# A change to a kernel

A Trainium2 kernel in raw Bass. Each change is traced through the code before it is run; then its result is given, and at the end why.

## The inputs

From the reference program:

~~~python
kernel_name = 'mk_decoder_preln_d1_seqx_r8_14d6cb'
~~~

The reference program's inputs, by name, type and shape:

~~~text
x: float32 [8, 128, 256]
ctx_2048: float32 [8, 128, 256]
L0_attn_W_dq: float32 [256, 128]
L0_attn_W_uq: float32 [128, 224]
L0_attn_W_qr: float32 [128, 32]
L0_attn_W_dkv: float32 [256, 170]
L0_attn_W_ukv: float32 [170, 480]
L0_attn_W_kr: float32 [256, 32]
L0_attn_W_o: float32 [256, 256]
L0_attn_q_ln_w: float32 [128]
L0_attn_q_ln_b: float32 [128]
L0_attn_kv_ln_w: float32 [170]
L0_attn_kv_ln_b: float32 [170]
L0_xattn_Wh: float32 [2, 128, 128]
L0_xattn_wg_w: float32 [256, 256]
L0_xattn_wo_w: float32 [256, 256]
L0_xattn_gn_gamma: float32 [256]
L0_xattn_gn_beta: float32 [256]
L0_ffn_gate_w: float32 [16, 256]
L0_ffn_w_gate_up: float32 [16, 256, 352]
L0_ffn_w_down: float32 [16, 176, 256]
L0_ffn_shared_gate_up: float32 [256, 704]
L0_ffn_shared_down: float32 [352, 256]
~~~

## The kernel

This version passes the check below. Parts that the changes do not touch are left out, as marked.

~~~python
import numpy as np
import concourse.bass as bass
from concourse import mybir
from contextlib import ExitStack
T = 128
B = 8
D = 256
KD = D // 128
H, DH = 16, 16
HN = 14
NOPE = HN * DH
ROPE = (H - HN) * DH
QP = D // 2
KP = 2 * D // 3
KPH = KP // 2
MW = QP + KP + 2 * ROPE
QW = D + ROPE
CH = 4
NC = H // CH
# ... lines 20 to 22 left out
I = 176
# ... lines 24 to 28 left out
LN_EPS, GN_EPS = 1e-5, 1e-3
# ... lines 30 to 35 left out
C_ID, C_ROPE, C_HEAD, C_DECAY = 0, 128, 128 + 4 * DH, 128 + 4 * DH + 8
# ... lines 37 to 73 left out
def decoder_layer(nc, x, x_t, ctx_in, table, table_b, table_r, w_m, w_q, w_kv, w_out, ln_q, ln_kv, wh, wh_t, wg, wo, gn,
# ... lines 75 to 78 left out
    with ctx:
        def sb(name, shape, dt=f32):
            return ctx.enter_context(nc.sbuf_tensor(name, shape, dt))
        def sem(name):
            return ctx.enter_context(nc.semaphore(name))
        ffn_in = nc.dram_tensor("ffn_in", [B * T, D], f32).ap()
        expert_out = nc.dram_tensor("expert_out", [DUMMY + BLOCKS * T, D], f32).ap()
        tab = sb("tab", [128, C_N])
        wm_s = sb("wm_s", [128, KD, MW])
        idf = tab[:, C_ID:C_ID + 128]
        tabr = wm_s[:].rearrange("p k n -> p (k n)")[:, 0:R_N]
# ... lines 90 to 96 stand in the diff
        lnq_s = sb("lnq_s", [128, 2])
        lnkv_s = sb("lnkv_s", [KPH, 2, 2])
        wh_s = sb("wh_s", [128, XH, HD])
        wg_s = sb("wg_s", [128, KD, D])
        wo_s = sb("wo_s", [128, KD, D])
        gn_s = sb("gn_s", [128, KD, 2])
        gate_s = sb("gate_s", [128, KD, 32])
        gu_s = sb("gu_s", [128, KD, E, 2 * I])
        dn_s = sb("dn_s", [IH, 2, E, D])
        sgu_s = sb("sgu_s", [128, KD, 2 * SI])
        x_s = sb("x_s", [128, B, D])
# ... lines 108 to 115 left out
        lat = sb("lat", [128, 2, QP + KP])
        cqT = sb("cqT", [128, 2, T])
        ckvT = sb("ckvT", [KPH, 2, 2, T])
        qk = sb("qk", [128, 2, 2 * D])
# ... lines 120 to 124 left out
        prT = sb("prT", [128, PR, CH, T])
        rden = sb("rden", [128, 2, H])
        den = sb("den", [128, 2, H])
        oT = sb("oT", [128, 2, KD, T])
        xb = sb("xb", [128, 2, D])
        bxT = sb("bxT", [128, 2, KD, T])
        cT = qx_s[:].rearrange("p b k t -> p (b k t)")[:, 0:B * D].rearrange("p (h b t) -> p h b t", h=XH, b=B)
        wht_s, whm_s = bxT[:, 0], bxT[:, 1]
        xTr = gu_s[:, 1, E // 2:, :].rearrange("p e n -> p (e n)")[:, 0:KD * B * T].rearrange(
            "p (k b t) -> p k b t", k=KD, b=B)
# ... lines 135 to 140 stand in the diff
        agp = sb("agp", [128, 2, 2, 2, 2])
# ... lines 142 to 149 stand in the diff
        NX = 3
        XPARTS = [(0, 1), (1, 2), (2, 8)]
        ld_x = [sem(f"ld_x{i}") for i in range(NX)]
        (ld_table, ld_table_b, ld_w_m, ld_w_q, ld_w_kv, ld_ln, ld_w_out, ld_ctx0, ld_ctx1, ld_wh, ld_wh_t,
         ld_wg_wo, ld_gate, ld_shared, ld_gate_up, ld_down) = [sem(n) for n in (
            "ld_table ld_table_b ld_w_m ld_w_q ld_w_kv ld_ln ld_w_out ld_ctx0 ld_ctx1 ld_wh ld_wh_t ld_wg_wo ld_gate "
            "ld_shared ld_gate_up ld_down").split()]
        ld_table_r, ld_identity, ld_x_t = sem("ld_table_r"), sem("ld_identity"), [sem(f"ld_x_t{i}") for i in range(2)]
        ld_decay = sem("ld_decay")
        pe_w_mean, dve_centred, dve_latents = sem("pe_w_mean"), sem("dve_centred"), sem("dve_latents")
        dve_block_hot, act_block_numbers, pool_block_numbers = sem("dve_block_hot"), sem("act_block_numbers"), sem("pool_block_numbers")
        set_ones, set_pool, set_mean = sem("set_ones"), sem("set_pool"), sem("set_mean")
        (pe_latents, pe_latents_T, pe_keys_values, pe_queries, pe_qk_T, pe_scores, pe_probs_T,
         pe_weighed, pe_rden_T, pe_attn_out, pe_x1_T, pe_cross_scores) = [sem(n) for n in (
            "pe_latents pe_latents_T pe_keys_values pe_queries pe_qk_T pe_scores pe_probs_T pe_weighed "
            "pe_rden_T pe_attn_out pe_x1_T pe_cross_scores").split()]
        pe_gates, dve_gates, act_last_gates = sem("pe_gates"), sem("dve_gates"), sem("act_last_gates")
        pe_wh_square, pe_ctx_keys, pe_ctx_values = sem("pe_wh_square"), sem("pe_ctx_keys"), sem("pe_ctx_values")
        chain = sem("chain")
        (dve_x_var, dve_queries, dve_qk_T, dve_row_max, dve_x1, dve_x1_var,
         dve_x1_normed, dve_latents_var, dve_latents_normed, dve_attn_normed, dve_rden) = [sem(n) for n in (
            "dve_x_var dve_queries dve_qk_T dve_row_max dve_x1 dve_x1_var dve_x1_normed "
            "dve_latents_var dve_latents_normed dve_attn_normed dve_rden").split()]
        (act_exp, act_keys_values, act_rden_T, act_probs_T, act_x1_T,
# ... lines 174 to 181 stand in the diff
            "dve_decayed pe_mix dve_mix_var pool_mix_rstd dve_mix_normed pe_mix_T act_mix_T pool_gated "
            "pe_cross_out dve_x2_var pool_x2_rstd dve_ffn_in pe_ffn_in_T act_ffn_in_T pe_logits").split()]
        pe_logits_T, act_logits_T = sem("pe_logits_T"), sem("act_logits_T")
        dve_x2, pe_shared_up = sem("dve_x2"), sem("pe_shared_up")
        (dve_logits, act_router_exp, dve_top2, pe_counts, dve_block_experts) = [sem(n) for n in (
            "dve_logits act_router_exp dve_top2 pe_counts dve_block_experts").split()]
        dve_slot_hot, pe_slot_table, dve_rows, dma_ffn_in = [sem(n) for n in "dve_slot_hot pe_slot_table dve_rows dma_ffn_in".split()]
        act_shared_silu, dve_shared_hidden, pe_shared_down, dve_shared_added = [sem(n) for n in (
            "act_shared_silu dve_shared_hidden pe_shared_down dve_shared_added").split()]
        dma_gathered = [sem(f"dma_gathered{i}") for i in range(RB)]
        dma_scattered = [sem(f"dma_scattered{i}") for i in range(RB)]
        (pe_block_T, dve_block_T, pe_expert_up, act_expert_silu, dve_hidden, pe_hidden_T, act_hidden_T,
         pe_expert_down, act_expert_out) = [sem(n) for n in (
            "pe_block_T dve_block_T pe_expert_up act_expert_silu dve_hidden pe_hidden_T act_hidden_T "
            "pe_expert_down act_expert_out").split()]
        dma_token_outputs = [sem(f"dma_token_outputs{i}") for i in range(B)]
        dve_ring = sem("dve_ring")
        dve_first_sum, dve_second_sum, dma_out = sem("dve_first_sum"), sem("dve_second_sum"), sem("dma_out")
# ... lines 200 to 202 left out
            return flat[:, at:at + cols]
        prr = [pr_s[:].rearrange("p r h t -> p (r h t)"), 0]
        ptr = [prT[:].rearrange("p r h t -> p (r h t)"), 0]
        qtr = [qkT[:].rearrange("p r h t -> p (r h t)"), 0]
        qkr = [qk[:].rearrange("p r t -> p (r t)"), 0]
        aT, atmp = sb("aT", [128, XH, T])[:], sb("atmp", [128, XH, T])[:]
        yh = [xh, xb]
        yT = [xT, bxT]
        zT = [oT, prr[0][:, 0:KD * 2 * T].rearrange("p (k b t) -> p k b t", k=KD, b=2)]
        mix_bank = [0, 6, 7, 1]
# ... lines 213 to 219 stand in the diff
        ffn_bank = lambda q: bank[4 if q < PAIRS - 1 else 2]
        xfT = ck_s
        lgx = carve(qtr, B * E + B)
        lg, second_gap = lgx[:, 0:B * E].rearrange("p (t e) -> p t e", t=B), lgx[:, B * E:]
        exx = carve(qtr, B * E + B)
        ex, second_exp = exx[:, 0:B * E].rearrange("p (t e) -> p t e", t=B), exx[:, B * E:]
        rest = carve(qtr, B * E).rearrange("p (t e) -> p t e", t=B)
        s8 = sb("s8", [128, 8, B])
        oh = carve(qtr, 2 * B * E).rearrange("p (k t e) -> p k t e", k=2, t=B)
        lgT = carve(qtr, 2 * B * E)
# ... lines 230 to 263 left out
        def xpart(b):
            return [i for i, (lo, hi) in enumerate(XPARTS) if lo <= b < hi][0]
        block = ctx.enter_context(nc.Block())
        @block.sync
        def _(sp):
            xv = x.rearrange("b p d -> p b d")
            sp.dma_start(wm_s[:], w_m.rearrange("(k p) n -> p k n", p=128)).then_inc(ld_w_m, 16)
            sp.dma_start(x_s[:, 0:1, :], xv[:, 0:1, :]).then_inc(ld_x[0], 16)
# ... lines 272 to 274 left out
            sp.dma_start(x_s[:, 1:2, :], xv[:, 1:2, :]).then_inc(ld_x[1], 16)
# ... lines 276 to 278 left out
            sp.dma_start(x_s[:, 2:8, :], xv[:, 2:8, :]).then_inc(ld_x[2], 16)
# ... lines 280 to 313 left out
            for t in range(B - 2):
                sp.wait_ge(dve_second_sum, t + 1)
                sp.dma_start(out[t, :, :], x_s[:, t, :]).then_inc(dma_out, 16)
            sp.wait_ge(dve_shared_added, PAIRS)
            sp.dma_start(out[B - 2, :, :], x_s[:, B - 2, :]).then_inc(dma_out, 16)
            for r in range(RB):
                sp.wait_ge(dma_scattered[r], 16 * len(range(r, BLOCKS, RB)))
            sp.wait_ge(dma_out, 16 * B)
        @block.gpsimd
        def _(pool):
            nc.gpsimd.memset(halfpow[:], -0.5).then_inc(set_pool, 1)
            nc.gpsimd.memset(v_s[:], 0.0).then_inc(set_pool, 1)
            pool.wait_ge(set_pool, 2)
            def rsqrt(kind, b, ready, done):
                pool.wait_ge(ready, b + 1)
                nc.gpsimd.tensor_tensor(rs[:, kind, b % 2, :], ve[:, kind, b % 2, :], halfpow[:, 0:1],
# ... lines 330 to 336 stand in the diff
                    pool.wait_ge(pe_rden_T, b)
# ... lines 338 to 345 stand in the diff
                if tiles(i + 2):
                    rsqrt_latent(i + 2)
                if tiles(i - 1):
                    rsqrt(LX1, i - 1, dve_x1_var, pool_x1_rstd)
            spread_rden(B - 1)
            rsqrt(LX1, B - 1, dve_x1_var, pool_x1_rstd)
            def rsqrt_pair(kind, q, ready, done):
                pool.wait_ge(ready, q + 1)
                nc.gpsimd.tensor_tensor(rsp[:, kind, q % 2, :], vep[:, kind, q % 2, :], halfpow[:, 0:2], ALU.pow).then_inc(done, 1)
# ... lines 355 to 375 left out
            for k in range(2):
                last = nc.gpsimd.tensor_tensor(num_b[:, 0, k * B:(k + 1) * B, :], num[:, k * B:(k + 1) * B, :],
                                               tabr[:, R_TOK:R_TOK + B].unsqueeze(2).to_broadcast([128, B, BLOCKS]), ALU.mult)
# ... lines 379 to 394 left out
        def _(pe):
            mm, tr = nc.tensor.matmul, nc.tensor.transpose
            def front_project(b):
                pe.wait_ge(ld_x_t[0 if b < 2 else 1], 16)
                if b >= 2:
                    pe.wait_ge(dve_queries, b)
                for k in range(KD):
                    if b == 0:
                        pe.wait_ge(dve_centred, k + 1)
                    last = mm(latent_bank(b)[:, 0:MW], xTr[:, k, b, :], wm_s[:, k, :], start=k == 0, stop=k == KD - 1)
                last.then_inc(pe_latents, 1)
            def weight_mean():
                pe.wait_ge(set_mean, 1)
                pe.wait_ge(ld_w_m, 16)
                for k in range(KD):
                    last = mm(bank[2][:, 0:MW], mean_w[:], wm_s[:, k, :], start=k == 0, stop=k == KD - 1)
                last.then_inc(pe_w_mean, 1)
            def latent_transpose(b):
                pe.wait_ge(dve_latents_normed, b + 1)
                tr(latent_bank(b)[:, 0:T], lat[:, b % 2, 0:QP], idf)
                for k in range(2):
                    last = tr(latent_bank(b)[0:KPH, (k + 1) * T:(k + 2) * T],
# ... lines 417 to 435 stand in the diff
                pe.wait_ge(act_keys_values, b + 1)
                if b == 1:
                    pe.wait_ge(act_ctx_keys, 4)
                if b == 2:
                    pe.wait_ge(act_ctx_values, 4)
                for k in range(4):
                    last = tr(qk_bank(b)[:, k * T:(k + 1) * T], qk[:, b % 2, k * 128:(k + 1) * 128], idf)
                last.then_inc(pe_qk_T, 1)
# ... lines 444 to 449 stand in the diff
                pe.wait_ge(dve_qk_T, b + 1)
                for g in range(2):
                    for r in range(NC):
                        rows = slice(32 * r, 32 * r + 32)
                        last = mm(score_bank(r)[:, g * 2 * T:(g + 1) * 2 * T].rearrange("p (h k) -> p h k", h=2),
                                  qkT[rows, b % 2, g, :], kbd[rows, b % 2, g, :, :], start=False, stop=g == 1,
                                  skip_group_check=True)
                last.then_inc(pe_scores, 1)
            def prob_transpose(n):
# ... lines 459 to 461 left out
                for h in range(CH):
                    last = tr(bank[2][:, h * T:(h + 1) * T], pr_s[:, n % 2, h, :], idf)
                last.then_inc(pe_probs_T, 1)
            def weigh_values(n):
                b, c = n // NC, n % NC
# ... lines 467 to 470 left out
                for h in range(CH):
                    v0 = (4 * half + h) * 2 * DH
                    v0 = VB - DH + v0 if par else v0
                    last = mm(bank[6][2 * DH * h:2 * DH * (h + 1), half * T:(half + 1) * T],
                              v_s[:, b % 3].rearrange("p a n -> p (a n)")[:, v0:v0 + 2 * DH], prT[:, n % PR, h, :],
                              start=c == 0, stop=c == NC - 1, skip_group_check=True)
# ... lines 477 to 479 left out
            def rden_transpose(b):
                pe.wait_ge(pool_rden_spread, b + 1)
                for k in range(KD):
                    last = mm(bank[6][:, (KD + k) * T:(KD + k + 1) * T], rdx[:, k * T:(k + 1) * T], idf,
                              start=False, stop=False, is_transpose=True, skip_group_check=True)
                last.then_inc(pe_rden_T, 1)
            def out_project(b):
                pe.wait_ge(dve_attn_normed, b + 1)
                pe.wait_ge(dve_qk_T, min(b + 3, B))
                if b == B - 2:
                    pe.wait_ge(act_x1_T, b)
                if b == B - 1:
                    pe.wait_ge(act_exp, NC * B - 2)
                for k in range(KD):
                    last = mm(out_bank(b)[:, 0:D], oT[:, b % 2, k, :], wout_s[:, k, :], start=k == 0, stop=k == KD - 1)
# ... lines 495 to 508 stand in the diff
                if b == 0:
                    pe.wait_ge(act_exp, NC * B - 3)
                for h in range(XH):
                    last = mm(bank[7][:, h * T:(h + 1) * T], ck_s[:, h, b, :], qx_s[:, b, XH + h, :],
                              start=b == 0 and h == 0, stop=b == B - 1, skip_group_check=True)
                last.then_inc(pe_cross_scores, 1)
            def wh_square():
                pe.wait_ge(ld_wh_t, 16)
                for h in range(XH):
# ... lines 518 to 526 left out
            def ctx_values(g, j):
                if g == 0:
                    pe.wait_ge(ld_wh, 16)
                    pe.wait_ge(act_ctx_keys, j + 1)
                else:
                    pe.wait_ge(act_keys_values, 3) if j else pe.wait_ge(dve_qk_T, 2)
                for u in range(2):
                    for h in range(XH):
                        last = mm(ctx_value_bank(g, j)[:, u * D + h * HD:u * D + (h + 1) * HD],
                                  cT[:, h, 4 * g + 2 * j + u, :], wh_s[:, h, :], start=True, stop=True)
                last.then_inc(pe_ctx_values, 1)
            def gates(q, m):
                if m == 0:
                    pe.wait_ge(act_x1_T, 2 * q + 2)
# ... lines 541 to 546 left out
            tiles = lambda b: 0 <= b < B
            pe.wait_ge(set_mean, 1)
            for k in range(7):
                mm(bank[7][:, 0:T], mean_w[:], mean_w[:], start=True, stop=True)
            weight_mean()
            wh_square()
            front_project(0)
            front_project(1)
            ctx_keys(0, 0)
            pe.wait_ge(ld_identity, 16)
            latent_transpose(0)
# ... lines 558 to 598 stand in the diff
                if tiles(i - 1):
                    pe.wait_ge(act_rden_T, i)
                    weigh_values(n - 2)
                    weigh_values(n - 1)
                if i == B - 1:
                    gates(2, 0)
                    gates(2, 1)
                if tiles(i + 1):
                    qk_transpose(i + 1)
# ... lines 608 to 631 stand in the diff
            rden_transpose(B - 1)
            cross_transpose(B - 2)
            cross_scores(0)
            cross_scores(1)
            out_project(B - 1)
            for b in range(2, B - 1):
                cross_scores(b)
            cross_transpose(B - 1)
            cross_scores(B - 1)
            gates(3, 0)
# ... lines 642 to 648 left out
            def mix_transpose(q):
# ... lines 650 to 652 left out
                for b in range(2):
                    for k in range(KD):
                        last = tr(bank[2][:, (2 * k + b) * T:(2 * k + b + 1) * T],
                                  yh[q % 2][:, b, k * 128:(k + 1) * 128], idf)
# ... lines 657 to 666 left out
            def ffn_transpose(q):
# ... lines 668 to 670 left out
                elif q:
                    pe.wait_ge(act_ffn_in_T, q)
                for b in range(2):
                    for k in range(KD):
                        last = tr(ffn_bank(q)[:, (2 * k + b) * T:(2 * k + b + 1) * T],
                                  x1_s[:, 2 * q + b, k * 128:(k + 1) * 128], idf)
# ... lines 677 to 685 left out
            def logits_transpose():
                pe.wait_ge(act_logits_T, 1)
                for b in range(2):
                    last = tr(bank[5][:, (2 + b) * T:(3 + b) * T], lgT[:, b * T:(b + 1) * T], idf)
                last.then_inc(pe_logits, 1)
            def shared_up(q, c, halves=(0, 1)):
# ... lines 692 to 695 left out
                elif q:
# ... lines 697 to 714 left out
            def count_pairs():
# ... lines 716 to 718 left out
                for t in range(B - 1):
                    mm(rank[:, (t + 1) * E:].rearrange("p (t e) -> p t e", e=E), onesb[:],
                       mb[:, t:t + 1, :].to_broadcast([128, B - 1 - t, E]), start=t == 0, stop=False,
# ... lines 722 to 736 left out
            def block_transpose(i):
# ... lines 738 to 741 left out
                for k in range(KD):
                    last = tr(bank[6 + i % 2][:, k * T:(k + 1) * T], bx[:, slot, k * 128:(k + 1) * 128], idf)
                last.then_inc(pe_block_T, 1)
            def hidden_transpose(i):
# ... lines 746 to 750 left out
                for k in range(2):
                    last = tr(hidden_bank(i)[0:IH, k * T:(k + 1) * T], bh[:, i % 2, k * IH:(k + 1) * IH], idf)
# ... lines 753 to 851 left out
        def _(act):
            copy = lambda o, i: nc.scalar.activation(o, i, ACT.Copy)
            def exps(n):
                act.wait_ge(dve_row_max, n + 1)
                if n >= 2:
                    act.wait_ge(pe_probs_T, n - 1)
                if n >= 2 * NC and n % NC == 0:
                    act.wait_ge(dve_rden, n // NC - 1)
                for h in range(CH):
                    d0 = n % NC // 2 * 8 + 2 * h + n % 2
                    last = nc.scalar.activation(pr_s[:, n % 2, h, :], score_bank(n)[:, h * T:(h + 1) * T], ACT.Exp,
                                                bias=mx[:, n % 4, h:h + 1], accum_out=den[:, n // NC % 2, d0:d0 + 1])
                last.then_inc(act_exp, 1)
            def kv_out(b):
                act.wait_ge(pe_keys_values, b + 1)
                if b >= 2:
                    act.wait_ge(pe_qk_T, b - 1)
                if b >= 3:
                    act.wait_ge(pe_weighed, NC * (b - 2))
                copy(qk[:, b % 2, D:D + NOPE], bank[3][:, 0:NOPE])
                copy(v_s[:, b % 3, :, 0:VB - DH].rearrange("p a (h e) -> p a h e", h=8)[:, :, :, 0:DH],
                     bank[3][:, NOPE:NOPE + D].rearrange("p (a h d) -> p a h d", a=2, h=8)).then_inc(act_keys_values, 1)
            def rdT_out(b):
                act.wait_ge(pe_rden_T, b + 1)
                if b >= 1:
                    act.wait_ge(dve_attn_normed, b)
                copy(rdT, bank[6][:, KD * T:2 * KD * T]).then_inc(act_rden_T, 1)
            def prT_out(n):
                act.wait_ge(pe_probs_T, n + 1)
                if n >= PR:
                    act.wait_ge(pe_weighed, n - PR + 1)
                copy(prT[:, n % PR, :, :].rearrange("p k t -> p (k t)"), bank[2][:]).then_inc(act_probs_T, 1)
# ... lines 884 to 890 stand in the diff
                                     ACT.Relu).then_inc(act_last_gates, 1)
            def latents_out(b):
                act.wait_ge(pe_latents_T, b + 1)
                nc.scalar.activation(cqT[:, b % 2, :], latent_bank(b)[:, 0:T], ACT.Identity, scale=lnq_s[:, 0:1], bias=lnq_s[:, 1:2])
                for k in range(2):
                    last = nc.scalar.activation(ckvT[:, b % 2, k, :], latent_bank(b)[0:KPH, (k + 1) * T:(k + 2) * T],
                                                ACT.Identity, scale=lnkv_s[:, k, 0:1], bias=lnkv_s[:, k, 1:2])
                last.then_inc(act_latents, 1)
            def wh_square_out():
# ... lines 900 to 908 left out
            tiles = lambda b: 0 <= b < B
# ... lines 910 to 914 left out
            act.dma_start(wq_s[:], w_q).then_inc(ld_w_q, 16)
            wh_square_out()
            ctx_keys_out(0, 0)
            act.wait_ge(ld_ln, 32)
            latents_out(0)
            ctx_keys_out(0, 1)
            kv_out(0)
            latents_out(1)
            ctx_values_out(0, 0)
# ... lines 924 to 950 stand in the diff
            prT_out(NC * B - 1)
            rdT_out(B - 1)
            x1T_out(B - 2)
            x1T_out(B - 1)
            def yT_out(q):
                act.wait_ge(pe_mix_T, q + 1)
                if q >= 2:
                    act.wait_ge(pool_gated, q - 1)
                for k in range(KD):
                    last = nc.scalar.activation(yT[q % 2][:, k, :, :].rearrange("p b t -> p (b t)"),
# ... lines 961 to 1030 left out
            act.dma_start(out[B - 1, :, :], x_s[:, B - 1, :]).then_inc(dma_out, 16)
        @block.vector
        def _(dve):
            V = nc.vector
            count = [0]
            def link(ins):
                count[0] += 1
                ins.then_inc(chain, 1)
                dve.wait_ge(chain, count[0])
            def variance(kind, b, src, eps, done):
                link(V.bn_stats(st[:, 0, :], src))
                link(V.bn_aggr(ag[:, kind, b % 2, :], st[:, 0, :]))
                V.tensor_scalar_add(ve[:, kind, b % 2, :], ag[:, kind, b % 2, 1:2], eps).then_inc(done, 1)
            def normalize(kind, b, o, src):
                return V.tensor_scalar(o, src, ag[:, kind, b % 2, 0:1], rs[:, kind, b % 2, :], ALU.subtract, ALU.mult)
            def x_variance(b):
# ... lines 1047 to 1053 stand in the diff
                    dve.wait_ge(act_exp, n - 3)
                V.tensor_reduce(mx[:, n % 4, :], score_bank(n)[:].rearrange("p (h k) -> p h k", h=CH), op=ALU.max,
                                axis=AX.X, negate=True).then_inc(dve_row_max, 1)
            def qk_out(b):
                dve.wait_ge(pe_qk_T, b + 1)
                if b >= 2:
                    dve.wait_ge(pe_scores, b - 1)
                V.tensor_copy(qkT[:, b % 2, 0:2, :], qk_bank(b)[:, 0:2 * T].rearrange("p (g t) -> p g t", g=2))
                for g in range(2):
                    last = V.tensor_tensor(kbd[:, b % 2, g, :, :],
                                           qk_bank(b)[:, (2 + g) * T:(3 + g) * T].unsqueeze(1).to_broadcast([128, 2, T]),
                                           tab[:, C_HEAD:C_HEAD + 2].unsqueeze(2).to_broadcast([128, 2, T]), ALU.mult)
                last.then_inc(dve_qk_T, 1)
            def rope(which, src, dst, done, scale=None):
                t = rope_t[:, which, :]
                cs = tab[:, C_ROPE:C_ROPE + 2 * ROPE]
                if scale is None:
                    link(V.tensor_tensor(t, src, cs, ALU.mult))
                else:
                    link(V.scalar_tensor_tensor(t, src, scale, cs, ALU.mult, ALU.mult))
                V.tensor_tensor(dst, t[:, 0:ROPE], t[:, ROPE:2 * ROPE], ALU.add).then_inc(done, 1)
            def q_out(b):
                dve.wait_ge(pe_queries, b + 1)
                if b >= 2:
                    dve.wait_ge(pe_qk_T, b - 1)
                link(V.tensor_copy(qk[:, b % 2, 0:NOPE], latent_bank(b)[:, 0:NOPE]))
                rope(0, latent_bank(b)[:, NOPE:NOPE + 2 * ROPE], qk[:, b % 2, NOPE:D], dve_queries)
            def latent_variance(b):
                dve.wait_ge(pe_latents, b + 1)
                V.bn_stats(st[:, 0, :], latent_bank(b)[:, 0:QP])
# ... lines 1084 to 1091 stand in the diff
                    dve.wait_ge(pe_latents_T, b - 1)
                    dve.wait_ge(pe_qk_T, b - 1)
                dve.wait_ge(pool_latents_rstd, b + 1)
# ... lines 1095 to 1104 stand in the diff
                                           lnkv_s[:, k, 0:1], lnkv_s[:, k, 1:2], ALU.mult, ALU.add)
                last.then_inc(dve_latents, 1)
            def centre_weights():
                dve.wait_ge(pe_w_mean, 1)
                for k in range(KD):
                    V.tensor_tensor(wm_s[:, k, :], wm_s[:, k, :], bank[2][:, 0:MW], ALU.subtract).then_inc(dve_centred, 1)
            def denominators(b):
                dve.wait_ge(act_exp, NC * (b + 1))
                if b >= 2:
                    dve.wait_ge(pool_rden_spread, b - 1)
# ... lines 1115 to 1119 left out
            def out_normalize(b):
                dve.wait_ge(pe_weighed, NC * (b + 1))
# ... lines 1122 to 1125 left out
            def residual_attention(b):
                dve.wait_ge(pe_attn_out, b + 1)
                V.tensor_tensor(x1_s[:, b, :], bank[3 if b < B - 1 else 0][:, 0:D], x_s[:, b, :], ALU.add).then_inc(dve_x1, 1)
            def x1_variance(b):
                dve.wait_ge(dve_x1, b + 1)
                variance(LX1, b, x1_s[:, b, :], LN_EPS, dve_x1_var)
            def x1_normalize(b):
                dve.wait_ge(pool_x1_rstd, b + 1)
                if b >= 2:
                    dve.wait_ge(pe_x1_T, b - 1)
                normalize(LX1, b, xb[:, b % 2, :], x1_s[:, b, :]).then_inc(dve_x1_normed, 1)
            V.memset(onesb[:], 1.0).then_inc(set_ones, 1)
            V.memset(mean_w[:], 1.0 / D).then_inc(set_mean, 1)
            x_variance(0)
            centre_weights()
            latent_variance(0)
            dve.wait_ge(ld_table, 16)
            latent_normalize(0)
            x_variance(1)
            latent_variance(1)
# ... lines 1146 to 1159 stand in the diff
                if tiles(i + 2):
                    latent_variance(i + 2)
                if i >= B - 2:
                    gates_out(i - (B - 2))
                if tiles(i - 1):
                    out_normalize(i - 1)
                if i == B - 1:
                    gates_out(2)
                if tiles(i + 1):
                    qk_out(i + 1)
                if tiles(i + 2):
# ... lines 1171 to 1183 stand in the diff
            x1_variance(B - 1)
            x1_normalize(B - 1)
            dve.wait_ge(pe_cross_scores, B)
            dve.wait_ge(ld_decay, 16)
            link(V.tensor_tensor(atmp, bank[7][:, 0:XH * T].rearrange("p (h t) -> p h t", h=XH),
                                 tab[:, C_DECAY:C_DECAY + XH * T].rearrange("p (h t) -> p h t", h=XH), ALU.mult))
            link(V.scalar_tensor_tensor(aT, atmp, -1.0, atmp, ALU.mult, ALU.max))
            V.tensor_scalar_max(aT, aT, 1.0).then_inc(dve_decayed, 1)
            def variance_pair(kind, q, src, eps, done):
                V.bn_stats(st[:, 0, :], src[:, 0, :])
                link(V.bn_stats(st[:, 1, :], src[:, 1, :]))
                V.bn_aggr(agp[:, kind, q % 2, 0, :], st[:, 0, :])
                link(V.bn_aggr(agp[:, kind, q % 2, 1, :], st[:, 1, :]))
# ... lines 1197 to 1213 left out
            def ffn_variance(q):
                dve.wait_ge(pe_cross_out, q + 1)
                V.tensor_tensor(x_s[:, 2 * q:2 * q + 2, :].rearrange("p b d -> p (b d)"), bank[cross_bank[q % 2]][:],
# ... lines 1217 to 1220 left out
                variance_pair(FFN, q, x_s[:, 2 * q:2 * q + 2, :], LN_EPS, dve_x2_var)
            def ffn_normalize(q):
                dve.wait_ge(pool_x2_rstd, q + 1)
                normalize_pair(FFN, q, x1_s[:, 2 * q:2 * q + 2, :], x_s[:, 2 * q:2 * q + 2, :]).then_inc(dve_ffn_in, 1)
# ... lines 1225 to 1231 left out
            def shared_add(q):
                dve.wait_ge(pe_shared_down, q + 1)
                pair = x_s[:, 2 * q:2 * q + 2, :].rearrange("p b d -> p (b d)")
# ... lines 1235 to 1251 left out
            iota = tab[:, C_IOTA:C_IOTA + E].unsqueeze(1).to_broadcast([128, B, E])
            wide = lambda s: s.unsqueeze(2).to_broadcast([128, B, E])
# ... lines 1254 to 1281 left out
            link(V.tensor_tensor(c, bank[2][:, B * E:(B + 1) * E].unsqueeze(2).to_broadcast([128, E, B]),
                                 tabr[:, R_THR:R_THR + B].unsqueeze(1).to_broadcast([128, E, B]), ALU.is_gt))
            link(V.reduce_sum(nb[:, 0, :], c, AX.X))
            link(V.tensor_tensor(cmp, nb[:, 0, :].unsqueeze(1).to_broadcast([128, E, E]),
# ... lines 1286 to 1289 left out
            link(V.tensor_tensor(t128[:, 0], bank[2][:, 0:B * E].rearrange("p (t e) -> p t e", e=E),
                                 nb[:, 2, :].unsqueeze(1).to_broadcast([128, B, E]), ALU.add))
            link(V.tensor_tensor(ohp, t128[:, 0:1].to_broadcast([128, 2, B, E]), oh, ALU.mult))
# ... lines 1293 to 1297 left out
            V.tensor_tensor(num, tabr[:, R_BLK:R_BLK + BLOCKS].unsqueeze(1).to_broadcast([128, 2 * B, BLOCKS]),
                                 posf[:, 2, :].unsqueeze(2).to_broadcast([128, 2 * B, BLOCKS]), ALU.is_equal).then_inc(dve_block_hot, 1)
            V.tensor_tensor(hot, tabr[:, R_SLOT:R_SLOT + T].unsqueeze(1).to_broadcast([128, 2 * B, T]),
                            posf[:, 1, :].unsqueeze(2).to_broadcast([128, 2 * B, T]), ALU.is_equal).then_inc(dve_slot_hot, 1)
# ... lines 1302 to 1317 left out
            link(V.tensor_tensor(bcmp, nb[0:1, 1, :].unsqueeze(1).to_broadcast([1, BLOCKS, E]),
                                 tabr[0:1, R_BLK:R_BLK + BLOCKS].unsqueeze(2).to_broadcast([1, BLOCKS, E]), ALU.is_le))
# ... lines 1320 to 1336 left out
            def weigh_pair(t):
                dve.wait_ge(dve_shared_added, min(t // 2 + 1, PAIRS - 1))
                for k in range(2):
                    for u in (t, t + 1):
                        dve.wait_ge(dve_first_sum, u + 1) if k else dve.wait_ge(dma_token_outputs[u], 16)
                        V.scalar_tensor_tensor(x_s[:, u, :], yg[u][:, k, :], top_w[k][:, u:u + 1], x_s[:, u, :],
# ... lines 1343 to 1363 left out
            for b in range(2):
# ... lines 1365 to 1367 left out
                V.tensor_tensor(x_s[:, t, :], last_pair_out(b), x_s[:, t, :], ALU.add).then_inc(dve_shared_added, 1)
def kernel(**inputs):
# ... lines 1370 to 1380 left out
    arrays = {
# ... lines 1382 to 1389 left out
        "w_kv": _np.concatenate([g[a + "W_ukv"][:, :NOPE],
                                 by_quadrant(g[a + "W_ukv"][:, NOPE:]).transpose(0, 3, 2, 1, 4, 5).reshape(KP, D)], 1),
# ... lines 1392 to 1415 left out
~~~

## The check

Each version is built for the chip and then run in the instruction-level simulator with its race detector on. The run must end, and the outputs must be finite and agree with the reference within bounds. A version can fail by a data race, a semaphore race, a deadlock, NaN or inf, wrong values, a read of memory that it has not written, or a refusal by the build. The simulator fills memory that was never written with NaN and refuses most reads of bytes that still belong to an earlier tile.

## Change 1, to the kernel above

~~~diff
--- before.py
+++ after.py
@@ -90,7 +90,7 @@
         tabb = sb("tabb", [128, 3 * 128], bf16)
         maskb, trib, idb = (tabb[:, i * 128:(i + 1) * 128] for i in range(3))
         onesb = sb("onesb", [128, 128], bf16)
-        halfpow = sb("halfpow", [128, 3])
+        halfpow = sb("halfpow", [128, B])
         wq_s = sb("wq_s", [128, QW])
         wkv_s = sb("wkv_s", [KPH, 2, NOPE + D])
         wout_s = sb("wout_s", [128, KD, D])
@@ -135,6 +135,7 @@
         rdx = bxT[:, 1].rearrange("p k t -> p (k t)")
         rdT = bxT[:, 0].rearrange("p k t -> p (k t)")
         st = sb("st", [128, 2, 6])
+        stx, agx = sb("stx", [128, B, 6]), sb("agx", [128, B, 2])
         ag = sb("ag", [128, 2, 2, 2])
         ve = sb("ve", [128, 2, 2, 1])
         rs = sb("rs", [128, 2, 2, 1])
@@ -142,8 +143,10 @@
         vep = sb("vep", [128, 2, 2, 2])
         rsp = sb("rsp", [128, 2, 2, 2])
         ag2 = sb("ag2", [128, 2, 2, 2])
-        ve2 = sb("ve2", [128, 2, 3])
-        rs2 = sb("rs2", [128, 2, 3])
+        vex = sb("vex", [128, B])
+        rsx = sb("rsx", [128, B])
+        ve2 = sb("ve2", [128, 2, 2])
+        rs2 = sb("rs2", [128, 2, 2])
         LX, LX1 = range(2)
         MIX, FFN = range(2)
         bank = [ctx.enter_context(nc.psum_tensor(f"bank{i}", [128, 512], f32)) for i in range(8)]
@@ -174,8 +177,8 @@
          act_latents, act_wh_square, act_ctx_keys, act_ctx_values) = [sem(n) for n in (
             "act_exp act_keys_values act_rden_T act_probs_T act_x1_T "
             "act_latents act_wh_square act_ctx_keys act_ctx_values").split()]
-        (pool_latents_rstd, pool_x1_rstd, pool_rden_spread) = [sem(n) for n in (
-            "pool_latents_rstd pool_x1_rstd pool_rden_spread").split()]
+        (pool_latents_rstd, pool_x_rstd, pool_x1_rstd, pool_rden_spread) = [sem(n) for n in (
+            "pool_latents_rstd pool_x_rstd pool_x1_rstd pool_rden_spread").split()]
         (dve_decayed, pe_mix, dve_mix_var, pool_mix_rstd, dve_mix_normed, pe_mix_T, act_mix_T,
          pool_gated, pe_cross_out, dve_x2_var, pool_x2_rstd, dve_ffn_in, pe_ffn_in_T, act_ffn_in_T,
          pe_logits) = [sem(n) for n in (
@@ -213,7 +216,7 @@
         latent_bank = lambda b: bank[6 if b == 1 else 4]
         score_bank = lambda n: bank[(7, 0, 1, 5)[n % NC]]
         qk_bank = lambda b: bank[3 if b else 5]
-        x1T_bank = lambda b: bank[4 if b < B - 4 else 3 if b < B - 1 else 0]
+        x1T_out_bank = lambda b: bank[3][:, D:2 * D] if b < B - 1 else bank[0][:, 0:D]
         ctx_key_bank = lambda g, h: bank[(6, 3)[h] if g else h]
         ctx_value_bank = lambda g, j: bank[3 if g else j]
         cross_bank = [3, 0]
@@ -330,7 +333,10 @@
                                         ALU.pow).then_inc(done, 1)
             def rsqrt_latent(b):
                 pool.wait_ge(dve_latents_var, b + 1)
-                nc.gpsimd.tensor_tensor(rs2[:, b % 2, :], ve2[:, b % 2, :], halfpow[:], ALU.pow).then_inc(pool_latents_rstd, 1)
+                nc.gpsimd.tensor_tensor(rs2[:, b % 2, :], ve2[:, b % 2, :], halfpow[:, 0:2], ALU.pow).then_inc(pool_latents_rstd, 1)
+            def rsqrt_x(n, lo, hi):
+                pool.wait_ge(dve_x_var, n)
+                nc.gpsimd.tensor_tensor(rsx[:, lo:hi], vex[:, lo:hi], halfpow[:, lo:hi], ALU.pow).then_inc(pool_x_rstd, 1)
             def spread_rden(b):
                 pool.wait_ge(dve_rden, b + 1)
                 if b >= 1:
@@ -338,8 +344,11 @@
                 nc.gpsimd.tensor_copy(rdx.rearrange("p (h d) -> p h d", h=H),
                                       rden[:, b % 2, :].unsqueeze(2).to_broadcast([128, H, DH])).then_inc(pool_rden_spread, 1)
             tiles = lambda b: 0 <= b < B
+            rsqrt_x(1, 0, 1)
             rsqrt_latent(0)
+            rsqrt_x(2, 1, 2)
             rsqrt_latent(1)
+            rsqrt_x(3, 2, B)
             for i in range(B):
                 if tiles(i - 1):
                     spread_rden(i - 1)
@@ -417,19 +426,19 @@
                               lat[:, b % 2, QP + k * KPH:QP + (k + 1) * KPH], idf)
                 last.then_inc(pe_latents_T, 1)
             def keys_values(b):
-                pe.wait_ge(act_latents, b + 1) if b < 2 else pe.wait_ge(dve_latents, b - 1)
                 if b == 1:
                     pe.wait_ge(act_keys_values, 1)
                 if b == 2:
                     pe.wait_ge(act_ctx_values, 3)
                 if b >= 3:
                     pe.wait_ge(dve_x1, b - 2)
+                if b >= 4:
+                    pe.wait_ge(act_x1_T, b - 3)
                 for k in range(2):
                     last = mm(bank[3][:, 0:NOPE + D], ckvT[:, b % 2, k, :], wkv_s[:, k, :], start=k == 0, stop=k == 1)
                 last.then_inc(pe_keys_values, 1)
             def queries(b):
-                if b >= 4:
-                    pe.wait_ge(act_x1_T, b - 3)
+                pe.wait_ge(act_latents, b + 1) if b < 2 else pe.wait_ge(dve_latents, b - 1)
                 mm(latent_bank(b)[:, 0:QW], cqT[:, b % 2, :], wq_s[:], start=True, stop=True).then_inc(pe_queries, 1)
             def qk_transpose(b):
                 pe.wait_ge(dve_queries, b + 1)
@@ -444,6 +453,8 @@
             def mask(b, r):
                 if b:
                     pe.wait_ge(act_exp, NC * (b - 1) + r + 1)
+                elif r == NC - 1:
+                    pe.wait_ge(dve_qk_T, 1)
                 mm(score_bank(r)[:].rearrange("p (h k) -> p h k", h=CH), idb, maskb.unsqueeze(1).to_broadcast([128, CH, T]),
                    start=True, stop=False, skip_group_check=True)
             def scores(b):
@@ -495,14 +506,11 @@
                 last.then_inc(pe_attn_out, 1)
             def cross_transpose(b):
                 pe.wait_ge(dve_x1_normed, b + 1)
-                if b < B - 4:
-                    pe.wait_ge(dve_latents, b + 3)
-                if b == B - 4:
-                    pe.wait_ge(dve_x1, b + 2)
-                if b == B - 3:
+                pe.wait_ge(dve_qk_T, min(b + 4, B))
+                if b >= B - 3:
                     pe.wait_ge(act_x1_T, b)
                 for k in range(KD):
-                    last = tr(x1T_bank(b)[:, k * T:(k + 1) * T], xb[:, b % 2, k * 128:(k + 1) * 128], idf)
+                    last = tr(x1T_out_bank(b)[:, k * T:(k + 1) * T], xb[:, b % 2, k * 128:(k + 1) * 128], idf)
                 last.then_inc(pe_x1_T, 1)
             def cross_scores(b):
                 pe.wait_ge(act_x1_T, b + 1)
@@ -558,41 +566,41 @@
             ctx_keys(0, 1)
             pe.wait_ge(ld_w_q, 16)
             pe.wait_ge(ld_w_kv, 16)
+            queries(0)
             keys_values(0)
-            queries(0)
             latent_transpose(1)
             ctx_values(0, 0)
             qk_transpose(0)
             ctx_values(0, 1)
-            keys_values(1)
-            queries(1)
             pe.wait_ge(ld_table_b, 16)
             mask(0, 0)
             pe.wait_ge(act_ctx_values, 2)
             mask(0, 1)
             mask(0, 2)
-            pe.wait_ge(dve_qk_T, 1)
             for i in range(B):
                 n = NC * i
                 mask(i, 3)
                 scores(i)
-                if i == B - 1:
-                    cross_transpose(i - 2)
+                if tiles(i + 1):
+                    queries(i + 1)
                 if tiles(i - 1):
                     prob_transpose(n - 1)
                     rden_transpose(i - 1)
+                if tiles(i + 1):
+                    keys_values(i + 1)
                 if i == B - 2:
                     pe.wait_ge(ld_wg_wo, 48)
                     gates(0, 0)
                     gates(0, 1)
+                if tiles(i + 2):
+                    front_project(i + 2)
                 if i == 0:
                     ctx_keys(1, 0)
                     ctx_keys(1, 1)
-                if tiles(i + 2):
-                    front_project(i + 2)
                 if i == 1:
                     ctx_values(1, 1)
                 if i == B - 1:
+                    cross_transpose(i - 2)
                     gates(1, 0)
                     gates(1, 1)
                 prob_transpose(n)
@@ -608,24 +616,21 @@
                     mask(i + 1, 0)
                     mask(i + 1, 1)
                 prob_transpose(n + 1)
+                if i == 0:
+                    ctx_values(1, 0)
                 if i == 1:
                     pe.wait_ge(ld_w_out, 16)
                 if tiles(i - 1):
                     out_project(i - 1)
+                if tiles(i - 2) and i < B - 1:
+                    cross_transpose(i - 2)
                 if tiles(i + 2):
                     latent_transpose(i + 2)
-                if i == 0:
-                    ctx_values(1, 0)
                 prob_transpose(n + 2)
                 weigh_values(n)
                 weigh_values(n + 1)
                 if tiles(i + 1):
                     mask(i + 1, 2)
-                if tiles(i - 2) and i < B - 1:
-                    cross_transpose(i - 2)
-                if tiles(i + 2):
-                    keys_values(i + 2)
-                    queries(i + 2)
             prob_transpose(NC * B - 1)
             weigh_values(NC * B - 2)
             weigh_values(NC * B - 1)
@@ -884,7 +889,7 @@
             def x1T_out(b):
                 act.wait_ge(pe_x1_T, b + 1)
                 copy(qx_s[:, b, XH:XH + KD, :].rearrange("p k t -> p (k t)"),
-                     x1T_bank(b)[:, 0:D]).then_inc(act_x1_T, 1)
+                     x1T_out_bank(b)).then_inc(act_x1_T, 1)
             def last_gates_out():
                 act.wait_ge(pe_gates, PAIRS)
                 nc.scalar.activation(qx_s[:, B - 2:B, 0:KD, :], bank[4][:].rearrange("p (k b t) -> p b k t", k=KD, b=2),
@@ -924,27 +929,27 @@
             ctx_values_out(0, 1)
             for i in range(B):
                 n = NC * i
+                exps(n)
+                if tiles(i - 1):
+                    prT_out(n - 1)
                 if tiles(i + 1):
                     kv_out(i + 1)
-                if i == B - 1:
-                    x1T_out(i - 2)
-                if tiles(i - 1):
-                    prT_out(n - 1)
-                exps(n)
                 if i == 0:
                     ctx_keys_out(1, 0)
                     ctx_keys_out(1, 1)
                 if i == 1:
                     ctx_values_out(1, 1)
+                if i == B - 1:
+                    x1T_out(i - 2)
                 if tiles(i - 1):
                     rdT_out(i - 1)
                 exps(n + 1)
                 prT_out(n)
                 exps(n + 2)
                 prT_out(n + 1)
-                exps(n + 3)
                 if i == 0:
                     ctx_values_out(1, 0)
+                exps(n + 3)
                 prT_out(n + 2)
                 if tiles(i - 2) and i < B - 1:
                     x1T_out(i - 2)
@@ -1047,7 +1052,16 @@
                 dve.wait_ge(ld_x[xpart(b)], 16)
                 link(V.bn_stats(st[:, 0, :], x_s[:, b, :]))
                 link(V.bn_aggr(ag[:, LX, b % 2, :], st[:, 0, :]))
-                V.tensor_scalar_add(ve2[:, b % 2, 2:3], ag[:, LX, b % 2, 1:2], LN_EPS).then_inc(dve_x_var, 1)
+                V.tensor_scalar_add(vex[:, b:b + 1], ag[:, LX, b % 2, 1:2], LN_EPS).then_inc(dve_x_var, 1)
+            def x_variances(lo, hi):
+                dve.wait_ge(ld_x[xpart(lo)], 16)
+                for b in range(lo, hi):
+                    last = V.bn_stats(stx[:, b, :], x_s[:, b, :])
+                link(last)
+                for b in range(lo, hi):
+                    last = V.bn_aggr(agx[:, b, :], stx[:, b, :])
+                link(last)
+                V.tensor_scalar_add(vex[:, lo:hi], agx[:, lo:hi, 1], LN_EPS).then_inc(dve_x_var, 1)
             def row_max(n):
                 dve.wait_ge(pe_scores, n // NC + 1)
                 if n >= 4:
@@ -1084,8 +1098,8 @@
                 link(V.bn_stats(st[:, 1, :], latent_bank(b)[:, QP:QP + KP]))
                 V.bn_aggr(ag2[:, b % 2, 0, :], st[:, 0, :])
                 link(V.bn_aggr(ag2[:, b % 2, 1, :], st[:, 1, :]))
-                dve.wait_ge(dve_x_var, b + 1)
-                V.scalar_tensor_tensor(ve2[:, b % 2, 0:2], ve2[:, b % 2, 2:3].to_broadcast([128, 2]), LN_EPS,
+                dve.wait_ge(dve_x_var, min(b + 1, 3))
+                V.scalar_tensor_tensor(ve2[:, b % 2, :], vex[:, b:b + 1].to_broadcast([128, 2]), LN_EPS,
                                        ag2[:, b % 2, :, 1], ALU.mult, ALU.add).then_inc(dve_latents_var, 1)
             def latent_normalize(b):
                 if b >= 2:
@@ -1095,10 +1109,11 @@
                 for j, (lo, hi) in enumerate(((0, QP), (QP, QP + KP))):
                     V.tensor_scalar(lat[:, b % 2, lo:hi], latent_bank(b)[:, lo:hi], ag2[:, b % 2, j, 0:1],
                                     rs2[:, b % 2, j:j + 1], ALU.subtract, ALU.mult)
-                rope(1, latent_bank(b)[:, QP + KP:MW], qk[:, b % 2, D + NOPE:2 * D], dve_latents_normed, rs2[:, b % 2, 2:3])
+                dve.wait_ge(pool_x_rstd, min(b + 1, 3))
+                rope(1, latent_bank(b)[:, QP + KP:MW], qk[:, b % 2, D + NOPE:2 * D], dve_latents_normed, rsx[:, b:b + 1])
             def latents_out(b):
                 dve.wait_ge(pe_latents_T, b + 1)
-                dve.wait_ge(pe_queries, b - 1)
+                dve.wait_ge(pe_keys_values, b - 1)
                 V.tensor_scalar(cqT[:, b % 2, :], latent_bank(b)[:, 0:T], lnq_s[:, 0:1], lnq_s[:, 1:2], ALU.mult, ALU.add)
                 for k in range(2):
                     last = V.tensor_scalar(ckvT[:, b % 2, k, :], latent_bank(b)[0:KPH, (k + 1) * T:(k + 2) * T],
@@ -1146,14 +1161,15 @@
             latent_normalize(1)
             q_out(0)
             qk_out(0)
-            x_variance(2)
+            x_variances(2, B)
             tiles = lambda b: 0 <= b < B
             for i in range(B):
                 if tiles(i - 1):
                     denominators(i - 1)
+                row_max(NC * i)
                 if tiles(i + 1):
                     q_out(i + 1)
-                for r in range(NC):
+                for r in range(1, NC):
                     row_max(NC * i + r)
                 if i == 0:
                     dve.wait_ge(ld_ln, 32)
@@ -1171,13 +1187,11 @@
                     latent_normalize(i + 2)
                 if tiles(i - 1):
                     residual_attention(i - 1)
+                    x1_variance(i - 1)
                 if tiles(i + 2):
                     latents_out(i + 2)
                 if tiles(i - 1):
-                    x1_variance(i - 1)
                     x1_normalize(i - 1)
-                if tiles(i + 3):
-                    x_variance(i + 3)
             denominators(B - 1)
             out_normalize(B - 1)
             residual_attention(B - 1)
~~~

### Trace

1. The hunks, in order.
 - `halfpow` goes from 3 to B columns. New `stx`, `agx`, `vex`, `rsx`; `ve2` and `rs2` shrink to two columns.
 - New semaphore `pool_x_rstd`.
 - `x1T_bank` (bank 4, 3, 0) becomes `x1T_out_bank` (bank 3 columns 256:512, or bank 0 columns 0:256).
 - Pool: `rsqrt_latent` uses two columns; `rsqrt_x` is called three times.
 - PE: `keys_values` loses the latents wait and gains `act_x1_T` for b >= 4. `queries` takes the latents wait and loses `act_x1_T`. `mask(0,3)` takes the `dve_qk_T` wait.
 - `cross_transpose` gets new waits and columns.
 - PE loop: `queries`, `keys_values`, `front_project`, `ctx_values(1,0)` and `cross_transpose` move.
 - ACT: `x1T_out` source; `exps(n)` and `ctx_values_out(1,0)` move earlier.
 - DVE: batched `x_variances`, `rsx` as the rope scale, the `latents_out` wait, `row_max` split, `x1_variance` earlier.

2. Who writes the new small buffers? `vex` column 0, column 1 and columns 2:8 come from increments 1, 2 and 3 of `dve_x_var`. Pool runs `rsqrt_x(1,0,1)`, `rsqrt_x(2,1,2)`, `rsqrt_x(3,2,B)` behind those values. `latent_variance(b)` waits for `min(b + 1, 3)`: 1, 2, 3, 3. `latent_normalize` waits likewise on `pool_x_rstd` before it reads `rsx[:, b:b+1]`. `agx[:, lo:hi, 1]` and `vex[:, lo:hi]` are both [128,6]. `halfpow` is filled whole by the memset. In `x_variances`, the last `bn_stats` and the last `bn_aggr` are linked on the chain. All bytes are written before they are read.

3. Can the Pool order stall? Pool alternates x(0), latent(0), x(1), latent(1), x(2..7). DVE produces `x_variance(0)`, `latent_variance(0)`, `x_variance(1)`, `latent_variance(1)`, then `x_variances(2, B)`. `latent_normalize(1)` needs `pool_x_rstd` 2 and not 3, so no cycle forms.

4. `keys_values` reads `ckvT` without a latents wait. Each call now follows `queries(b)` on the PE queue, which waits `act_latents` b+1 or `dve_latents` b-1. For overwriting, DVE `latents_out(b)` waits `pe_keys_values` b-1, that is `keys_values(b-2)`, which comes after `queries(b-2)`. The skill's TensorE page has matmuls start and complete in program order, so both `cqT` and `ckvT` are free.

5. Bank 4 and bank 6 as latent banks. `queries(2)` at i=1 needs `dve_latents` 1, after DVE has read the transposes. `front_project(3)` waits `dve_queries` 3, after `q_out(2)` has read bank 4. `queries(1)` uses bank 6; `qk_transpose(1)` waits `dve_queries` 2 before the first `weigh_values(0)` there. The dropped `act_x1_T` wait protected an x1T use of bank 4 that no longer exists.

6. First trip, deadlock check. PE: mask(0,3), scores(0), queries(1), keys_values(1), front_project(2), ctx_keys. DVE: row_max(0) (needs `pe_scores` 1), then q_out(1). ACT: exps(0), kv_out(1), ctx_keys_out twice, exps(1), prT_out(0), exps(2), prT_out(1), ctx_values_out(1,0), exps(3). PE `ctx_values(1,0)` wants `dve_qk_T` 2; DVE reaches `qk_out(1)` after row_max(3), which needs only `pe_scores` 1. The trip proceeds. The inner waits of `ctx_keys` are left out.

7. Middle trip i=3. `queries(4)` wants `dve_latents` 3, given at the end of DVE trip 2. `keys_values(4)` wants `dve_x1` 2 and `act_x1_T` 1, both given in trip 2. `kv_out(4)` wants `pe_weighed` 8, given by `weigh_values` up to 7, reached in trip 2. `exps(12)` wants `pe_probs_T` 11, also given in trip 2. In the last trip, `cross_transpose(5)` wants `act_x1_T` 5, from `x1T_out(4)` in trip 6. No cycle appears.

8. Bank 3 in trips 2 to 6. PE issues `out_project(i - 1)` and then at once `cross_transpose(i - 2)`. For i=3, `out_project(2)` writes bank 3 columns 0:256 and raises `pe_attn_out` to 3. DVE `residual_attention(2)` then reads `bank[3][:, 0:D]`. `cross_transpose(1)` writes bank 3 columns 256:512. What holds that write until the DVE read is over?

9. Its waits are `dve_x1_normed` 2 and `dve_qk_T` min(5, 8) = 5; the `act_x1_T` wait starts at b=5. `dve_x1_normed` 2 comes from `x1_normalize(1)` in DVE trip 2. At i=3, `dve_qk_T` 5 comes from `qk_out(4)`, which stands before `latent_normalize(5)` and `residual_attention(2)` in DVE trip 3. Neither implies `dve_x1` 3. The first PE wait that does is `keys_values(5)` in trip 4 (`dve_x1` 3). The transpose and the residual read are therefore unordered.

10. Do disjoint columns excuse it? The Trainium skill's PSUM page says TensorE writing and VectorE reading one bank and quadrant at the same time is a collision, even at disjoint columns. Both accesses span all 128 partitions. The old code waited `dve_x1` b+2 at b = B-4, its first x1T use of bank 3, and kept earlier ones in bank 4. The kernel also waits `act_rden_T` before `weigh_values(n - 2)` writes bank 6 columns 128:256, while the ACT read covers columns 256:512; that guard makes sense at bank level.

11. A second pair exists: ACT `x1T_out(1)` reads bank 3 columns 256:512 after `pe_x1_T` 2, with no wait on `dve_x1` 3, while DVE may still be reading columns 0:256. The same page counts two readers as a collision.

12. Other bank 3 hand-overs close. `keys_values(b)` waits `act_x1_T` b-3 and `dve_x1` b-2. `out_project(6)` waits `act_x1_T` 6. `cross_transpose(6)` waits `dve_x1_normed` 7, which follows `residual_attention(6)`.

13. Weighing: values, initialisation and progress hold on the printed lines. The fault met first should be the unordered use of bank 3 by PE `cross_transpose(0)` and DVE `residual_attention(1)` in trip i=2. It recurs through trip 6. The doubt left is whether the detector works by bank or only by bytes, since the bytes are disjoint. A PSUM bank conflict is the forecast.

Verdict before the run: it fails with a data race (chance of passing: 30 in 100).

### Result

The version failed with a data race.

~~~text
PsumBankConflict: PSUM bank conflict (core 0): DVE READ(bank3) and the earlier PE WRITE(bank3) both use PSUM bank 3, partitions 0-31, and nothing orders them: the earlier instruction is PE instruction #201 and engine DVE is only synchronized with PE instructions through #199.
Prior Instruction I-820 :  PE Matmult out=[dt.float32@bank3_set+384:[[512, 128], [1, 128]]] in=[dt.float32@tab_set:[[472, 128], [1, 128]], dt.float32@xb_set+128:[[512, 128], [1, 128]]] start_tensor_calc=True stop_tensor_calc=True is_transpose=True tile_size=(128, 128) tile_position=(0, 0)  update:S[pe_x1_T]++1
Current Instruction I-3974 : DVE TensorTensor wait:S[pe_attn_out]>=2 out=[dt.float32@x1_s_set+256:[[2048, 128], [1, 256]]] in=[dt.float32@bank3_set:[[512, 128], [1, 256]], dt.float32@x_s_set+256:[[2048, 128], [1, 256]]] op=AluOpType.add  update:S[dve_x1]++1
~~~

## Trying a fix

Steps 8 and 9 found it. PE #201 (`bank3_set+384`) is `cross_transpose(0)`, k=1; the DVE read, `pe_attn_out` >= 2, is `residual_attention(1)`. Its wait reaches PE only through #199. A repair can supply `dve_x1` b + 2 before the transposes for b = 0 to 4.

~~~diff
--- before.py
+++ after.py
@@ -508,4 +508,6 @@
                 pe.wait_ge(dve_x1_normed, b + 1)
                 pe.wait_ge(dve_qk_T, min(b + 4, B))
+                if b < B - 3:
+                    pe.wait_ge(dve_x1, b + 2)
                 if b >= B - 3:
                     pe.wait_ge(act_x1_T, b)
~~~

The wait puts `residual_attention(b + 1)` before the transposes, and through `pe_x1_T` before ACT's read. No cycle shows: `out_project(b + 1)` is issued just before, and `latent_normalize` needs only earlier PE work. For b = 5 the count would deadlock, as `out_project(6)` comes later; `dve_x1_normed` 6 suffices there. The left-out waits in `ctx_keys` and `gates` remain the main risk, since the change reorders work around them. Chance of passing: 83 in 100.

The patched version passed the check.

The pass confirms that the `dve_x1` wait closes the reported pair and adds no deadlock; the patched version was not run on a chip. It cures the fault, and the moves of the change stay. Given up, in trips 2 to 6, is the overlap of the residual read of bank 3 with the transposes of `cross_transpose` and with the PE work queued behind them. The inner waits of `ctx_keys` and `gates`, which the forecast names as the main risk, are left out of the listing, and the pass shows no fault there.

## Why change 1 failed

The deciding rule is on the Trainium skill's PSUM page: two engines may not use one bank and quadrant unordered, even in disjoint columns. Before the change, x1T for b < 4 used bank 4, and b = 4, its first use of bank 3, waited `dve_x1` 6.

A chip would be exposed too: by that page, overlapping accesses raise `PSUM_COLLISION` and corrupt reads (not run).

The trace in hindsight. The forecast was right. Steps 8 to 10 decided it, and step 13 named the exact pair.

Step 9 is false in one place: "The first PE wait that does is `keys_values(5)` in trip 4". `queries(5)` comes earlier in that trip and waits `dve_latents` 4, raised by `latents_out(5)`, which follows `residual_attention(2)` and the `dve_x1` 3 wait of `x1_variance(2)` on DVE. Both waits come after the transpose, so the finding stands.

The result settles step 13's doubt: the detector works by bank. Step 11's second pair, `x1T_out(1)` against `residual_attention(2)`, is absent from the patched version, since `pe_x1_T` 2 then follows `dve_x1` 3. Step 6 left the inner waits of `ctx_keys` open.

To carry over. When a change moves a TensorE output into the free columns of a PSUM bank, list every other engine's access to that bank in the same quadrants, and require that waits order each one with the write, so that one is complete before the other starts. A wait on an earlier instruction of the same engine does not order the later read.
